# A change to a kernel

A Trainium2 kernel in raw Bass. Each change is traced through the code before it is run; then its result is given, and at the end why.

## The inputs

From the reference program:

~~~python
kernel_name = 'mk_xattn_ffn_d1_seqx_r8_8c7588'
~~~

The reference program's inputs, by name, type and shape:

~~~text
x: float32 [128, 64, 128]
ctx_1024: float32 [128, 64, 128]
L0_xattn_wq: float32 [128, 128]
L0_xattn_bq: float32 [128]
L0_xattn_wk: float32 [128, 128]
L0_xattn_bk: float32 [128]
L0_xattn_wv: float32 [128, 128]
L0_xattn_bv: float32 [128]
L0_xattn_wo: float32 [128, 128]
L0_xattn_bo: float32 [128]
L0_xattn_rel_emb: float32 [129, 8]
L0_ffn_w1s: float32 [128, 512]
L0_ffn_w2s: float32 [128, 512]
L0_ffn_w3s: float32 [512, 128]
L0_ffn_W1: float32 [8, 128, 512]
L0_ffn_W2: float32 [8, 128, 512]
L0_ffn_W3: float32 [8, 512, 128]
L0_ffn_Wg: float32 [128, 8]
~~~

## The kernel

This version passes the check below. Parts that the changes do not touch are left out, as marked.

~~~python
from contextlib import ExitStack
import concourse.bass as bass
from concourse import mybir
P = 128
F32 = mybir.dt.float32
I32 = mybir.dt.int32
ALU = mybir.AluOpType
ACT = mybir.ActivationFunctionType
AX = mybir.AxisListType.X
BATCHES, SEQ, DIM = 128, 64, 128
HEADS, HEAD = 16, 8
TOKENS = BATCHES * SEQ
TILES = TOKENS // P
GROUP_TILES = 4
GTOK = GROUP_TILES * P
GB = GTOK // SEQ
GROUPS = TOKENS // GTOK
QUADS, QH = HEADS // 4, 4
MAX_REL = 64
NREL = 2 * MAX_REL
INTER = 512
IC = INTER // P
EXPERTS = 8
RTILE = 256
ROUTED_TILES = TOKENS // RTILE + EXPERTS - 1
EPS = 1e-5
SCALE = float(HEAD) ** -0.5
POS_BANKS = 2 * SEQ // 4
def xattn_moe(nc, x, ctx_1024, wq, bq, wk, bk, wv, bv, wo, bo, rel_emb, w1s, w2s, w3s, W1, W2, W3, Wg, out):
    x_rows = x.rearrange("b s d -> (b s) d").rearrange("(n t p) d -> n p t d", t=GROUP_TILES, p=P)
    ctx_rows = ctx_1024.rearrange("b s d -> (b s) d").rearrange("(n t p) d -> n p t d", t=GROUP_TILES, p=P)
    out_rows = out.rearrange("b s d -> (b s) d").rearrange("(n t p) d -> n p t d", t=GROUP_TILES, p=P)
    q_d = nc.dram_tensor("q_scratch", [DIM, TOKENS], F32).ap()
    k_d = nc.dram_tensor("k_scratch", [DIM, TOKENS], F32).ap()
    v_d = nc.dram_tensor("v_scratch", [TOKENS, DIM], F32).ap()
    attn_d = nc.dram_tensor("attn_scratch", [QUADS, GROUPS, P, 2 * SEQ], F32).ap()
    sorted_x = nc.dram_tensor("sorted_x", [ROUTED_TILES * RTILE, DIM], F32).ap()
    sorted_y = nc.dram_tensor("sorted_y", [ROUTED_TILES * RTILE, DIM], F32).ap()
    v_groups = v_d.rearrange("(n t p) d -> n p t d", t=GROUP_TILES, p=P)
    v_keys = v_d.rearrange("(n b j) c -> n j b c", b=GB, j=SEQ)
    sorted_x_tiles = sorted_x.rearrange("(k t p) d -> k p t d", t=2, p=P)
    sorted_y_tiles = sorted_y.rearrange("(k t p) d -> k p t d", t=2, p=P)
    with ExitStack() as ctx:
        def sb(name, shape, dt=F32):
            return ctx.enter_context(nc.sbuf_tensor(name, shape, dt))
        def sem(name):
            return ctx.enter_context(nc.semaphore(name))
        ident = sb("ident", [P, P])
        ones = sb("ones", [P, 512])
        lower = sb("lower", [P, P])
        zero_row = sb("zero_row", [P, P])
        head_mask = sb("head_mask", [P, HEADS])
        quad_mask = sb("quad_mask", [P, QH])
        sum_heads = sb("sum_heads", [P, 2, 32])
        rel_rows = sb("rel_rows", [P, HEADS, HEAD])
        rel_t = sb("rel_t", [P, NREL])
        wq_s, wk_s, wv_s, wo_s = (sb(n, [DIM, DIM]) for n in ("wq_s", "wk_s", "wv_s", "wo_s"))
        wg_s = sb("wg_s", [DIM, P])
        bq_s, bk_s = sb("bq_s", [DIM, 1]), sb("bk_s", [DIM, 1])
        bv_s, bo_s = sb("bv_s", [P, DIM]), sb("bo_s", [P, DIM])
        w1s_s, w2s_s = sb("w1s_s", [DIM, INTER]), sb("w2s_s", [DIM, INTER])
        w3s_s = sb("w3s_s", [P, IC, DIM])
        expert_down = sb("expert_down", [P, EXPERTS])
        tile_starts = sb("tile_starts", [P, TOKENS // RTILE])
        tile_numbers = sb("tile_numbers", [P, ROUTED_TILES])
        big = sb("big", [P, 3 * TOKENS])
        pos_t = big[:, 0:2 * TOKENS].rearrange("p (r t) -> p r t", r=2)
        q_pos = big[:, 2 * TOKENS:3 * TOKENS].rearrange("p (i b) -> p i b", i=SEQ)
        acc = big[:, 0:TOKENS]
        xn2 = big[:, TOKENS:2 * TOKENS]
        xn2_t = big[:, 2 * TOKENS:3 * TOKENS]
        work = sb("work", [P, 10240])
        def ring(at, n, size):
            return work[:, at:at + n * size].rearrange("p (s f) -> p s f", s=n)
        x_in, ctx_in, xn = ring(0, 2, GTOK), ring(1024, 2, GTOK), ring(2048, 2, GTOK)
        xn_t, ctx_t = ring(3072, 2, GTOK), ring(4096, 2, GTOK)
        q_out, k_out, v_out = ring(5120, 2, GTOK), ring(6144, 2, GTOK), ring(7168, 2, GTOK)
        k_exp = ring(0, 2, 4 * GTOK)
        prob = ring(4096, 2, 2 * GTOK)
        prob_t = ring(6144, 2, 2 * GTOK)
        ln_stats = sb("ln_stats", [P, GROUP_TILES, 6])
        ln_mv = sb("ln_mv", [P, GROUP_TILES, 2])
        ln_std = sb("ln_std", [P, GROUP_TILES])
        ln_rstd = sb("ln_rstd", [P, GROUP_TILES])
        eps_s = sb("eps_s", [P, 1])
        wait_word = sb("wait_word", [P, 1])
        parity = sb("parity", [P, 2])
        rel_win = sb("rel_win", [P, 2, NREL, 2])
        pos_g = sb("pos_g", [P, 2, 2, GTOK])
        q_g = sb("q_g", [P, 2, GTOK])
        k_g = sb("k_g", [P, 2, GTOK])
        v_g = sb("v_g", [P, 2, GB, 32])
        v_exp = sb("v_exp", [P, 2, GB, 2, 32])
        row_max = sb("row_max", [P, 2, GROUP_TILES * 2, 2])
        den_r = sb("den_r", [P, 2, 2 * SEQ])
        attn_o = sb("attn_o", [P, 2, 2 * SEQ])
        x_in3, xb, xn3 = ring(0, 2, GTOK), ring(1024, 2, GTOK), ring(2048, 2, GTOK)
        attn_in = ring(3072, 2, GTOK)
        xn3_t = ring(4096, 2, GTOK)
        logits = work[:, 5120:5120 + 512].rearrange("p (t e) -> p t e", e=EXPERTS)
        hit = work[:, 5632:6144].rearrange("p (t e) -> p t e", e=EXPERTS)
        chosen = work[:, 6144:6656].rearrange("p (e t) -> p e t", e=EXPERTS)
        seen = work[:, 6656:7168].rearrange("p (e t) -> p e t", e=EXPERTS)
        place = work[:, 7168:7680].rearrange("p (e t) -> p e t", e=EXPERTS)
        starts_hit = work[:, 7680:7936].rearrange("p (e k) -> p e k", e=EXPERTS)
        tiles_hit = work[:, 7936:7936 + ROUTED_TILES * EXPERTS].rearrange("p (k e) -> p k e", e=EXPERTS)
        best = sb("best", [P, TILES])
        rank = sb("rank", [P, TILES])
        count = sb("count", [P, EXPERTS])
        total = sb("total", [P, EXPERTS])
        n_tiles = sb("n_tiles", [P, EXPERTS])
        tiles_end = sb("tiles_end", [P, EXPERTS])
        base = sb("base", [P, EXPERTS])
        row_f = sb("row_f", [P, TILES])
        row_i = sb("row_i", [P, TILES], I32)
        expert_f = sb("expert_f", [P, ROUTED_TILES])
        expert_i = sb("expert_i", [P, ROUTED_TILES], I32)
        gate = ring(0, 2, GTOK)
        hidden_t = ring(1024, 2, IC * GTOK)
        rhidden_t = ring(5120, 3, IC * RTILE)
        rx_t = ring(8192, 3, RTILE)
        rx = sb("rx", [P, 3, RTILE])
        ry = sb("ry", [P, 3, RTILE])
        rw1, rw2, rw3 = (sb(n, [P, 3, INTER]) for n in ("rw1", "rw2", "rw3"))
        y_in = ring(0, 2, GTOK)
        ps = ctx.enter_context(nc.psum_tensor("ps", [P, 8, 512], F32))
        eps_made, sums_made = sem("eps_made"), sem("sums_made")
        consts_made, idents_made = sem("consts_made"), sem("idents_made")
        weights_loaded, zeros_stored = sem("weights_loaded"), sem("zeros_stored")
        rel_transposed, rel_copied = sem("rel_transposed"), sem("rel_copied")
        qkv_weights_loaded = sem("qkv_weights_loaded")
        ctx_loaded = [sem(f"ctx_loaded{s}") for s in range(2)]
        in_loaded = [sem(f"in_loaded{s}") for s in range(2)]
        stats_done, mv_done, std_done, rstd_done, ln_done = (sem(n) for n in (
            "stats_done", "mv_done", "std_done", "rstd_done", "ln_done"))
        in_transposed, xn_t_copied, ctx_t_copied = sem("in_transposed"), sem("xn_t_copied"), sem("ctx_t_copied")
        q_projected, k_projected, v_projected = sem("q_projected"), sem("k_projected"), sem("v_projected")
        q_copied, k_copied, v_copied, q_turned = sem("q_copied"), sem("k_copied"), sem("v_copied"), sem("q_turned")
        qkv_stored = [sem(f"qkv_stored{s}") for s in range(2)]
        window_made, pos_made = sem("window_made"), sem("pos_made")
        pos_copied_act, pos_copied_dve = sem("pos_copied_act"), sem("pos_copied_dve")
        posq_loaded = [sem(f"posq_loaded{s}") for s in range(2)]
        k_loaded = [sem(f"k_loaded{s}") for s in range(2)]
        v_loaded = [sem(f"v_loaded{s}") for s in range(2)]
        k_expanded, k_expanded_act, v_expanded = sem("k_expanded"), sem("k_expanded_act"), sem("v_expanded")
        scored, maxed, shifted, exped = sem("scored"), sem("maxed"), sem("shifted"), sem("exped")
        prob_turned, prob_t_copied = sem("prob_turned"), sem("prob_t_copied")
        attended, den_inverted, normed = sem("attended"), sem("den_inverted"), sem("normed")
        attn_stored = [sem(f"attn_stored{s}") for s in range(2)]
        res_loaded = [sem(f"res_loaded{s}") for s in range(2)]
        biased, o_projected, x2_done = sem("biased"), sem("o_projected"), sem("x2_done")
        stats2, mv2, std2, rstd2, ln2 = (sem(n) for n in ("stats2", "mv2", "std2", "rstd2", "ln2"))
        xn3_kept, xn3_turned, xn3_t_copied = sem("xn3_kept"), sem("xn3_turned"), sem("xn3_t_copied")
        logit_made, logit_copied = sem("logit_made"), sem("logit_copied")
        route_step, ranked, routed, scattered = sem("route_step"), sem("ranked"), sem("routed"), sem("scattered")
        up_made, gated, hidden_made = sem("up_made"), sem("gated"), sem("hidden_made")
        down_made, added = sem("down_made"), sem("added")
        tile_loaded = [sem(f"tile_loaded{s}") for s in range(3)]
        rx_turned, rx_t_copied = sem("rx_turned"), sem("rx_t_copied")
        r_up_made, r_gated, r_hidden_made = sem("r_up_made"), sem("r_gated"), sem("r_hidden_made")
        r_down_made, ry_copied = sem("r_down_made"), sem("ry_copied")
        ry_stored = [sem(f"ry_stored{s}") for s in range(3)]
        y_gathered = [sem(f"y_gathered{s}") for s in range(2)]
        summed, out_stored = sem("summed"), sem("out_stored")
        N_QKV_WEIGHTS, N_WEIGHTS = 6, 9
        block = ctx.enter_context(nc.Block())
        def pairs(eng, step, first, last):
            with eng.Fori(0, (last - first) // 2) as m:
                for par in range(2):
                    step(m * 2 + (first + par), (first + par) % 2)
        def triples(eng, step, first, last):
            with eng.Fori(0, (last - first) // 3) as m:
                for par in range(3):
                    step(m * 3 + (first + par), (first + par) % 3)
        def early(n, depth=2):
            return isinstance(n, int) and n < depth
        def first_use(quad, n):
            return isinstance(quad, int) and early(n)
        def quads(eng, body):
            body(0)
            with eng.Fori(0, QUADS - 1) as m:
                body(m + 1)
        def round_of(n, slot, depth=2):
            return (n - slot) // depth + 1
        @block.sync
        def _(sp):
            def load_in(n, s):
                if not early(n):
                    sp.wait_ge(ln_done, n - 1)
                sp.dma_start(x_in[:, s, :].rearrange("p (t d) -> p t d", d=DIM), x_rows[n]).then_inc(in_loaded[s], 16)
                if not early(n):
                    sp.wait_ge(in_transposed, n - 1)
                sp.dma_start(ctx_in[:, s, :].rearrange("p (t d) -> p t d", d=DIM), ctx_rows[n]).then_inc(ctx_loaded[s], 16)
# ... lines 194 to 207 left out
            for h in range(0, HEADS, 4):
                sp.dma_start(rel_rows[:, h:h + 4, :],
                             rel_emb[1:NREL + 1, :].rearrange("r (a d) -> r a d", a=1).to_broadcast([NREL, 4, HEAD]),
                             ).then_inc(weights_loaded, 16)
            pairs(sp, load_in, 2, GROUPS)
            sp.wait_ge(consts_made, 1)
            sp.dma_start(wg_s[:, 0:EXPERTS], Wg).then_inc(zeros_stored, 16)
            sp.dma_start(sorted_x.rearrange("(t p) d -> p t d", p=P),
                         zero_row[:, :].rearrange("p (a d) -> p a d", a=1).to_broadcast([P, 2 * ROUTED_TILES, P]),
                         ).then_inc(zeros_stored, 16)
            for s in range(2):
                sp.wait_ge(qkv_stored[s], 48 * GROUPS // 2)
            def load_k(quad, n, s):
                if not first_use(quad, n):
                    sp.wait_ge(k_expanded, quad * GROUPS + n - 1)
                    sp.wait_ge(k_expanded_act, quad * GROUPS + n - 1)
                sp.dma_start(k_g[:, s, :], k_d[:, bass.ds(n * GTOK, GTOK)]).then_inc(k_loaded[s], 16)
            def load_q(quad, n, s):
                if not first_use(quad, n):
                    sp.wait_ge(scored, quad * GROUPS + n - 1)
                sp.dma_start(q_g[:, s, :], q_d[:, bass.ds(n * GTOK, GTOK)]).then_inc(posq_loaded[s], 16)
            def load_pos(n, s):
                sp.dma_start(pos_g[:, s, :, :], pos_t[:, :, bass.ds(n * GTOK, GTOK)]).then_inc(posq_loaded[s], 16)
            def load_v(quad, n, s):
                if not first_use(quad, n):
                    sp.wait_ge(v_expanded, quad * GROUPS + n - 1)
                for hp in range(2):
                    sp.dma_start(v_g[hp:P:2, s, :, :],
                                 v_keys[n][:, :, bass.ds(quad * 32, 32)]).then_inc(v_loaded[s], 16)
            def store_attn(quad, n, s):
                sp.wait_ge(normed, quad * GROUPS + n + 1)
                sp.dma_start(attn_d[quad, n], attn_o[:, s, :]).then_inc(attn_stored[s], 16)
            def attend_quad(quad):
# ... lines 241 to 258 left out
                def step(n, s):
                    load_k(quad, n, s)
                    load_q(quad, n, s)
                    load_pos(n, s)
                    load_v(quad, n, s)
                    store_attn(quad, n - 4, s)
                pairs(sp, step, 4, GROUPS)
            quads(sp, attend_quad)
            for n in range(GROUPS - 4, GROUPS):
# ... lines 268 to 270 left out
            def load_res(n, s):
                if not early(n):
                    sp.wait_ge(x2_done, n - 1)
                sp.dma_start(x_in3[:, s, :].rearrange("p (t d) -> p t d", d=DIM), x_rows[n]).then_inc(res_loaded[s], 16)
                for quad in range(QUADS):
                    sp.dma_start(attn_in[32 * quad:32 * quad + 32, s, :].rearrange("c (b t) -> c b t", b=4),
                                 attn_d[quad, n].rearrange("(b c) t -> c b t", b=4)).then_inc(res_loaded[s], 16)
            load_res(0, 0)
            load_res(1, 1)
            pairs(sp, load_res, 2, GROUPS)
            sp.wait_ge(routed, 1)
            sp.wait_ge(scattered, 16 * TILES)
            def load_tile(k, s):
                if not early(k, 3):
                    sp.wait_ge(r_down_made, k - 2)
                sp.dma_start(rx[:, s, :].rearrange("p (t d) -> p t d", d=DIM), sorted_x_tiles[k]).then_inc(tile_loaded[s], 16)
                e = sp.value_load(expert_i[0:1, bass.ds(k, 1)], min_val=0, max_val=EXPERTS - 1)
                sp.dma_start(rw1[:, s, :], W1[e]).then_inc(tile_loaded[s], 16)
                sp.dma_start(rw2[:, s, :], W2[e]).then_inc(tile_loaded[s], 16)
                sp.dma_start(rw3[:, s, :].rearrange("p (c d) -> p c d", d=DIM),
                             W3[e].rearrange("(c p) d -> p c d", p=P)).then_inc(tile_loaded[s], 16)
            def store_tile(k, s):
                sp.wait_ge(ry_copied, k + 1)
                sp.dma_start(sorted_y_tiles[k], ry[:, s, :].rearrange("p (t d) -> p t d", d=DIM)).then_inc(ry_stored[s], 16)
            for k in range(3):
                load_tile(k, k)
            def step(k, s):
                load_tile(k, s)
                store_tile(k - 3, s)
            triples(sp, step, 3, ROUTED_TILES)
            for k in range(ROUTED_TILES - 3, ROUTED_TILES):
                store_tile(k, k % 3)
            with sp.Fori(0, GROUPS) as n:
# ... lines 304 to 308 left out
        def _(pool):
# ... lines 310 to 326 left out
            pool.iota(tile_starts[:, :], pattern=[[RTILE, TOKENS // RTILE]], base=0, channel_multiplier=0,
                      allow_small_or_imprecise_dtypes=True).then_inc(idents_made, 1)
            pool.iota(tile_numbers[:, :], pattern=[[1, ROUTED_TILES]], base=0, channel_multiplier=0,
                      allow_small_or_imprecise_dtypes=True).then_inc(idents_made, 1)
            def turn_q(n, s):
                pool.wait_ge(q_copied, n + 1)
                pool.tensor_copy(q_pos[:, :, bass.ds(n * GB, GB)].rearrange("p i b -> p b i"),
                                 q_out[:, s, :].rearrange("p (b i) -> p b i", i=SEQ)).then_inc(q_turned, 1)
            pairs(pool, turn_q, 0, GROUPS)
            pool.wait_ge(sums_made, 5)
            def expand_v(g, s):
                pool.wait_ge(v_loaded[s], round_of(g, s) * 32)
                if not early(g):
                    pool.wait_ge(attended, g - 1)
                for pair in range(2):
                    last = pool.tensor_tensor(v_exp[:, s, :, pair, :], v_g[:, s, :, :],
                                              sum_heads[:, pair:pair + 1, :].to_broadcast([P, GB, 32]), ALU.mult)
                last.then_inc(v_expanded, 1)
            expand_v(0, 0)
            expand_v(1, 1)
            pairs(pool, expand_v, 2, QUADS * GROUPS)
            def stage3(n, s):
                pool.wait_ge(res_loaded[s], round_of(n, s) * (16 + 16 * QUADS))
                if not early(n):
                    pool.wait_ge(x2_done, n - 1)
                for t in range(GROUP_TILES):
                    last = pool.tensor_tensor(xb[:, s, t * DIM:(t + 1) * DIM], x_in3[:, s, t * DIM:(t + 1) * DIM],
                                              bo_s[:, :], ALU.add)
                last.then_inc(biased, 1)
            def keep_xn(n, s):
                pool.wait_ge(ln2, n + 1)
                pool.tensor_copy(xn2[:, bass.ds(n * GTOK, GTOK)], xn3[:, s, :]).then_inc(xn3_kept, 1)
            stage3(0, 0)
            stage3(1, 1)
            def step(n, s):
                keep_xn(n - 2, s)
                stage3(n, s)
            pairs(pool, step, 2, GROUPS)
            keep_xn(GROUPS - 2, 0)
            keep_xn(GROUPS - 1, 1)
            pool.wait_ge(routed, 1)
            pool.wait_ge(zeros_stored, 32)
            pool.wait_ge(xn3_kept, GROUPS)
            for t in range(TILES):
                pool.indirect_dma_start(
                    out=sorted_x, out_offset=bass.IndirectOffsetOnAxis(ap=row_i[:, t:t + 1], axis=0),
                    in_=xn2[:, t * P:(t + 1) * P], in_offset=None).then_inc(scattered, 16)
            for s in range(3):
                pool.wait_ge(ry_stored[s], 16 * (ROUTED_TILES // 3))
            pool.wait_ge(added, GROUPS)
            for n in range(GROUPS):
                s = n % 2
                if n >= 2:
                    pool.wait_ge(summed, n - 1)
                for t in range(GROUP_TILES):
                    tt = n * GROUP_TILES + t
                    pool.indirect_dma_start(
                        out=y_in[:, s, t * DIM:(t + 1) * DIM], out_offset=None, in_=sorted_y,
                        in_offset=bass.IndirectOffsetOnAxis(ap=row_i[:, tt:tt + 1], axis=0)).then_inc(y_gathered[s], 16)
        @block.scalar
        def _(act):
            act.wait_ge(qkv_weights_loaded, 16 * N_QKV_WEIGHTS)
            def deviation(n, var_done, done):
                act.wait_ge(var_done, n + 1)
                act.activation(ln_std[:, :], ln_mv[:, :, 1], ACT.Sqrt, bias=eps_s[:, 0:1]).then_inc(done, 1)
            def copy_in(n, s):
                act.wait_ge(in_transposed, n + 1)
                if not early(n):
                    act.wait_ge(v_projected, n - 1)
                act.activation(xn_t[:, s, :], ps[:, 0, :], ACT.Identity).then_inc(xn_t_copied, 1)
                act.activation(ctx_t[:, s, :], ps[:, 1, :], ACT.Identity).then_inc(ctx_t_copied, 1)
            def project(n, s):
                if not early(n):
                    act.wait_ge(qkv_stored[s], round_of(n, s) * 48 - 48)
                    act.wait_ge(q_turned, n - 1)
                act.wait_ge(q_projected, n + 1)
                act.activation(q_out[:, s, :], ps[:, 2, :], ACT.Identity, bias=bq_s[:, 0:1]).then_inc(q_copied, 1)
                act.wait_ge(k_projected, n + 1)
                act.activation(k_out[:, s, :], ps[:, 3, :], ACT.Identity, bias=bk_s[:, 0:1]).then_inc(k_copied, 1)
            def store_qkv(n, s):
                act.wait_ge(q_copied, n + 1)
                act.dma_start(q_d[:, bass.ds(n * GTOK, GTOK)], q_out[:, s, :]).then_inc(qkv_stored[s], 16)
                act.wait_ge(k_copied, n + 1)
                act.dma_start(k_d[:, bass.ds(n * GTOK, GTOK)], k_out[:, s, :]).then_inc(qkv_stored[s], 16)
                act.wait_ge(v_copied, n + 1)
                act.dma_start(v_groups[n], v_out[:, s, :].rearrange("p (t d) -> p t d", d=DIM)).then_inc(qkv_stored[s], 16)
            act.wait_ge(eps_made, 1)
            deviation(0, mv_done, std_done)
            copy_in(0, 0)
            deviation(1, mv_done, std_done)
            copy_in(1, 1)
            project(0, 0)
            def step(n, s):
                deviation(n, mv_done, std_done)
                store_qkv(n - 2, s)
                copy_in(n, s)
                project(n - 1, 1 - s)
            pairs(act, step, 2, GROUPS)
            store_qkv(GROUPS - 2, 0)
            project(GROUPS - 1, 1)
            store_qkv(GROUPS - 1, 1)
            def exp(quad, n, s):
                act.wait_ge(shifted, quad * GROUPS + n + 1)
                act.activation(prob[:, s, :], prob[:, s, :], ACT.Exp, scale=SCALE).then_inc(exped, 1)
            def copy_prob_t(quad, n, s):
                act.wait_ge(prob_turned, quad * GROUPS + n + 1)
                if not first_use(quad, n):
                    act.wait_ge(attended, quad * GROUPS + n - 1)
                act.activation(prob_t[:, s, :].rearrange("p (r t) -> p r t", r=2), ps[:, 4:6, :],
                               ACT.Identity).then_inc(prob_t_copied, 1)
            def expand_k(quad, n, s):
                act.wait_ge(k_loaded[s], (quad * (GROUPS // 2) + round_of(n, s)) * 16)
                if not first_use(quad, n):
                    act.wait_ge(scored, quad * GROUPS + n - 1)
                out = k_exp[:, s, :].rearrange("p (b r j h) -> p b r j h", r=2, j=SEQ, h=2)
                for h in range(2, QH):
                    last = act.activation(out[:, :, h // 2, :, h % 2],
                                          k_g[:, s, :].rearrange("p (b j) -> p b j", j=SEQ), ACT.Identity,
                                          scale=quad_mask[:, h:h + 1])
                last.then_inc(k_expanded_act, 1)
            def attend_quad(quad):
# ... lines 448 to 463 left out
                    if k == 22:
                        expand_k(quad, 1, 1)
                exp(quad, 0, 0)
                expand_k(quad, 2, 0)
                def step(n, s):
                    copy_prob_t(quad, n - 2, s)
                    exp(quad, n - 1, 1 - s)
                    expand_k(quad, n + 1, 1 - s)
                step(2, 0)
                step(3, 1)
                pairs(act, step, 4, GROUPS - 2)
                step(GROUPS - 2, 0)
                copy_prob_t(quad, GROUPS - 3, 1)
                exp(quad, GROUPS - 2, 0)
            quads(act, attend_quad)
            copy_prob_t(QUADS - 1, GROUPS - 2, 0)
            exp(QUADS - 1, GROUPS - 1, 1)
            copy_prob_t(QUADS - 1, GROUPS - 1, 1)
            def stage3(n, s):
                act.wait_ge(xn3_turned, n + 1)
                act.activation(xn2_t[:, bass.ds(n * GTOK, GTOK)], ps[:, 2 + s, :], ACT.Identity)
                if not early(n):
                    act.wait_ge(logit_made, n - 1)
                act.activation(xn3_t[:, s, :], ps[:, 2 + s, :], ACT.Identity).then_inc(xn3_t_copied, 1)
            deviation(0, mv2, std2)
            def step(n, s):
                deviation(n + 1, mv2, std2)
                stage3(n, s)
            step(0, 0)
            step(1, 1)
            pairs(act, step, 2, GROUPS - 2)
            step(GROUPS - 2, 0)
            stage3(GROUPS - 1, 1)
            def gelu(n, s):
                for c in range(IC):
                    act.wait_ge(up_made, n * IC + (c + 1))
                    if not (isinstance(n, int) and n == 0 and c < 2):
                        act.wait_ge(hidden_made, n * IC + (c - 1))
                    act.activation(gate[:, c % 2, :], ps[:, c % 2, :], ACT.Gelu).then_inc(gated, 1)
            gelu(0, 0)
            gelu(1, 1)
            pairs(act, gelu, 2, GROUPS)
            def expert(k, s):
                act.wait_ge(rx_turned, k + 1)
                if not early(k, 3):
                    act.wait_ge(r_up_made, (k - 2) * IC)
                act.activation(rx_t[:, s, :], ps[:, 6, 0:RTILE], ACT.Identity).then_inc(rx_t_copied, 1)
                for c in range(IC):
                    act.wait_ge(r_up_made, k * IC + (c + 1))
                    if not (isinstance(k, int) and k == 0 and c < 2):
                        act.wait_ge(r_hidden_made, k * IC + (c - 1))
                    act.activation(gate[:, c % 2, 0:RTILE], ps[:, c % 2, 0:RTILE], ACT.Gelu).then_inc(r_gated, 1)
            for k in range(3):
                expert(k, k)
            triples(act, expert, 3, ROUTED_TILES)
        @block.tensor
        def _(pe):
            pe.wait_ge(qkv_weights_loaded, 16 * N_QKV_WEIGHTS)
            pe.wait_ge(idents_made, 7)
            def turn_in(n, s):
                pe.wait_ge(ln_done, n + 1)
                pe.wait_ge(ctx_loaded[s], round_of(n, s) * 16)
                if not early(n, 1):
                    pe.wait_ge(xn_t_copied, n)
                    pe.wait_ge(ctx_t_copied, n)
                for t in range(GROUP_TILES):
                    pe.transpose(ps[:, 0, t * P:(t + 1) * P], xn[:, s, t * DIM:(t + 1) * DIM], ident[:, :])
                    last = pe.transpose(ps[:, 1, t * P:(t + 1) * P], ctx_in[:, s, t * DIM:(t + 1) * DIM], ident[:, :])
                last.then_inc(in_transposed, 1)
            def project(n, s):
                pe.wait_ge(xn_t_copied, n + 1)
                pe.wait_ge(ctx_t_copied, n + 1)
                if not early(n, 1):
                    pe.wait_ge(q_copied, n)
                    pe.wait_ge(k_copied, n)
                    pe.wait_ge(v_copied, n)
                pe.matmul(ps[:, 2, :], wq_s[:, :], xn_t[:, s, :], start=True, stop=True).then_inc(q_projected, 1)
                pe.matmul(ps[:, 3, :], wk_s[:, :], ctx_t[:, s, :], start=True, stop=True).then_inc(k_projected, 1)
                for t in range(GROUP_TILES):
                    last = pe.matmul(ps[:, 4, t * P:(t + 1) * P], ctx_t[:, s, t * P:(t + 1) * P], wv_s[:, :],
                                     start=True, stop=True)
                last.then_inc(v_projected, 1)
            turn_in(0, 0)
            def step(n, s):
                turn_in(n + 1, 1 - s)
                project(n, s)
            step(0, 0)
            step(1, 1)
            pairs(pe, step, 2, GROUPS - 2)
            step(GROUPS - 2, 0)
            project(GROUPS - 1, 1)
            pe.wait_ge(weights_loaded, 16 * N_WEIGHTS)
            pe.transpose(ps[:, 7, 0:P], rel_rows[:, :, :].rearrange("p h d -> p (h d)"), ident[:, :]).then_inc(rel_transposed, 1)
            pe.wait_ge(q_turned, GROUPS)
            pe.wait_ge(sums_made, 5)
            pe.wait_ge(v_copied, GROUPS)
            pe.wait_ge(k_copied, GROUPS)
# ... lines 561 to 579 left out
            def turn_prob(quad, n, s):
                g = quad * GROUPS + n
                pe.wait_ge(exped, g + 1)
                if not (first_use(quad, n) and n == 0):
                    pe.wait_ge(prob_t_copied, g)
                for pair in range(2):
                    for t in range(GROUP_TILES):
                        last = pe.transpose(ps[:, 4 + pair, t * P:(t + 1) * P],
                                            prob[:, s, t * 256 + pair * P:t * 256 + pair * P + P], ident[:, :])
                last.then_inc(prob_turned, 1)
# ... lines 590 to 609 left out
            def attend_quad(quad):
# ... lines 611 to 635 left out
                def step(n, s):
                    score(quad, n, s)
                    turn_prob(quad, n - 1, 1 - s)
                    attend(quad, n - 2, s)
                step(2, 0)
                step(3, 1)
                pairs(pe, step, 4, GROUPS)
            quads(pe, attend_quad)
            turn_prob(QUADS - 1, GROUPS - 1, 1)
# ... lines 645 to 648 left out
            def project_out(n, s):
                pe.wait_ge(res_loaded[s], round_of(n, s) * (16 + 16 * QUADS))
                if not early(n):
                    pe.wait_ge(x2_done, n - 1)
                for t in range(GROUP_TILES):
                    last = pe.matmul(ps[:, s, t * DIM:(t + 1) * DIM], attn_in[:, s, t * P:(t + 1) * P], wo_s[:, :],
                                     start=True, stop=True)
                last.then_inc(o_projected, 1)
            def turn_xn(n, s):
                pe.wait_ge(ln2, n + 1)
                if not early(n):
                    pe.wait_ge(xn3_t_copied, n - 1)
                for t in range(GROUP_TILES):
                    last = pe.transpose(ps[:, 2 + s, t * P:(t + 1) * P], xn3[:, s, t * DIM:(t + 1) * DIM], ident[:, :])
                last.then_inc(xn3_turned, 1)
            def make_logits(n, s):
                pe.wait_ge(xn3_t_copied, n + 1)
                if not early(n):
                    pe.wait_ge(logit_copied, n - 1)
                for t in range(GROUP_TILES):
                    last = pe.matmul(ps[:, 4 + s, t * P:(t + 1) * P], xn3_t[:, s, t * P:(t + 1) * P], wg_s[:, :],
                                     start=True, stop=True)
                last.then_inc(logit_made, 1)
            project_out(0, 0)
            project_out(1, 1)
            turn_xn(0, 0)
            def step(n, s):
                project_out(n, s)
                turn_xn(n - 1, 1 - s)
                make_logits(n - 2, s)
            step(2, 0)
            step(3, 1)
            pairs(pe, step, 4, GROUPS)
            turn_xn(GROUPS - 1, 1)
            make_logits(GROUPS - 2, 0)
            make_logits(GROUPS - 1, 1)
            pe.wait_ge(ranked, 1)
            pe.matmul(ps[:, 6, 0:EXPERTS], lower[:, :], count[:, :], start=True, stop=True)
            pe.matmul(ps[:, 7, 0:EXPERTS], ones[:, 0:P], count[:, :], start=True, stop=True).then_inc(ranked, 1)
            pe.wait_ge(logit_copied, GROUPS)
            def up(n):
                for c in range(IC):
                    if not (isinstance(n, int) and n == 0 and c < 2):
                        pe.wait_ge(hidden_made, n * IC + (c - 1))
                    xs = xn2_t[:, bass.ds(n * GTOK, GTOK)]
                    pe.matmul(ps[:, c % 2, :], w1s_s[:, c * P:(c + 1) * P], xs, start=True, stop=True)
                    pe.matmul(ps[:, 2 + c % 2, :], w2s_s[:, c * P:(c + 1) * P], xs, start=True, stop=True).then_inc(up_made, 1)
            def down(n, s):
                pe.wait_ge(hidden_made, n * IC + IC)
                if not early(n):
                    pe.wait_ge(added, n - 1)
                for t in range(GROUP_TILES):
                    for c in range(IC):
                        last = pe.matmul(ps[:, 4 + s, t * DIM:(t + 1) * DIM],
                                         hidden_t[:, s, c * GTOK + t * P:c * GTOK + (t + 1) * P], w3s_s[:, c, :],
                                         start=(c == 0), stop=(c == IC - 1))
                last.then_inc(down_made, 1)
            up(0)
            def step(n, s):
                up(n)
                down(n - 1, 1 - s)
            step(1, 1)
            pairs(pe, step, 2, GROUPS)
            down(GROUPS - 1, 1)
            def turn_tile(k, s):
                pe.wait_ge(tile_loaded[s], round_of(k, s, 3) * 64)
                if not early(k, 1):
                    pe.wait_ge(rx_t_copied, k)
                for t in range(2):
                    last = pe.transpose(ps[:, 6, t * P:(t + 1) * P], rx[:, s, t * DIM:(t + 1) * DIM], ident[:, :])
                last.then_inc(rx_turned, 1)
            def r_up(k, s, cs):
                for c in cs:
                    if c == 0:
                        pe.wait_ge(rx_t_copied, k + 1)
                    if not (isinstance(k, int) and k == 0 and c < 2):
                        pe.wait_ge(r_hidden_made, k * IC + (c - 1))
                    pe.matmul(ps[:, c % 2, 0:RTILE], rw1[:, s, c * P:(c + 1) * P], rx_t[:, s, :], start=True, stop=True)
                    pe.matmul(ps[:, 2 + c % 2, 0:RTILE], rw2[:, s, c * P:(c + 1) * P], rx_t[:, s, :],
                              start=True, stop=True).then_inc(r_up_made, 1)
            def r_down(k, s):
                pe.wait_ge(r_hidden_made, k * IC + IC)
                if not early(k, 1):
                    pe.wait_ge(ry_copied, k)
                for t in range(2):
                    for c in range(IC):
                        last = pe.matmul(ps[:, 4, t * DIM:(t + 1) * DIM],
                                         rhidden_t[:, s, c * RTILE + t * P:c * RTILE + (t + 1) * P],
                                         rw3[:, s, c * DIM:(c + 1) * DIM], start=(c == 0), stop=(c == IC - 1))
                last.then_inc(r_down_made, 1)
            pe.wait_ge(added, GROUPS)
            turn_tile(0, 0)
            r_up(0, 0, range(IC))
            turn_tile(1, 1)
            def step(k, s, last=False):
                r_up(k, s, (0, 1))
                r_down(k - 1, (s - 1) % 3)
                r_up(k, s, (2, 3))
                if not last:
                    turn_tile(k + 1, (s + 1) % 3)
            triples(pe, step, 1, ROUTED_TILES - 2)
            step(ROUTED_TILES - 2, 1)
            step(ROUTED_TILES - 1, 2, last=True)
            r_down(ROUTED_TILES - 1, 2)
        @block.vector
        def _(dve):
            dve.memset(eps_s[:, :], EPS).then_inc(eps_made, 1)
            dve.wait_ge(idents_made, 4)
            for hp in range(2):
                last = dve.tensor_reduce(parity[:, hp:hp + 1], ident[:, hp:P:2], AX, ALU.add)
            last.then_inc(sums_made, 1)
            dve.wait_ge(sums_made, 1)
            for h in range(QH):
                dve.tensor_scalar(sum_heads[:, h // 2, HEAD * h:HEAD * h + HEAD], ones[:, 0:HEAD], parity[:, h % 2:h % 2 + 1],
                                  None, ALU.mult).then_inc(sums_made, 1)
            def layer_norm(n, x_of, out_of, sems, before_write, between=lambda: None):
                stats, mv, std, rstd, done = sems
                dve.memset(wait_word[:, :], 0.0)
                for t in range(GROUP_TILES):
                    last = dve.bn_stats(ln_stats[:, t, :], x_of(t))
                last.then_inc(stats, 1)
                dve.wait_ge(stats, n + 1)
                dve.memset(wait_word[:, :], 0.0)
                for t in range(GROUP_TILES):
                    last = dve.bn_aggr(ln_mv[:, t, :], ln_stats[:, t, :])
                last.then_inc(mv, 1)
                between()
                dve.wait_ge(std, n + 1)
                dve.reciprocal(ln_rstd[:, :], ln_std[:, :]).then_inc(rstd, 1)
                dve.wait_ge(rstd, n + 1)
                before_write()
                for t in range(GROUP_TILES):
                    last = dve.tensor_scalar(out_of(t), x_of(t), ln_mv[:, t, 0:1], ln_rstd[:, t:t + 1],
                                             ALU.subtract, ALU.mult)
                last.then_inc(done, 1)
            def norm_in(n, s, between=lambda: None):
                dve.wait_ge(in_loaded[s], round_of(n, s) * 16)
                def free():
                    if not early(n):
                        dve.wait_ge(in_transposed, n - 1)
                layer_norm(n, lambda t: x_in[:, s, t * DIM:(t + 1) * DIM], lambda t: xn[:, s, t * DIM:(t + 1) * DIM],
                           (stats_done, mv_done, std_done, rstd_done, ln_done), free, between)
            def copy_v(n, s):
                dve.wait_ge(v_projected, n + 1)
                if not early(n):
                    dve.wait_ge(qkv_stored[s], round_of(n, s) * 48 - 48)
                dve.tensor_tensor(v_out[:, s, :].rearrange("p (t d) -> p t d", d=DIM),
                                  ps[:, 4, :].rearrange("p (t d) -> p t d", d=DIM),
                                  bv_s[:, :].rearrange("p (a d) -> p a d", a=1).to_broadcast([P, GROUP_TILES, DIM]),
                                  ALU.add).then_inc(v_copied, 1)
# ... lines 799 to 801 left out
            def step(n, s):
                norm_in(n, s, between=lambda: copy_v(n - 2, s))
            step(2, 0)
            step(3, 1)
            pairs(dve, step, 4, GROUPS)
            copy_v(GROUPS - 2, 0)
            copy_v(GROUPS - 1, 1)
# ... lines 809 to 811 left out
            def expand_k(quad, n, s):
                dve.wait_ge(k_loaded[s], (quad * (GROUPS // 2) + round_of(n, s)) * 16)
                if not first_use(quad, n):
                    dve.wait_ge(scored, quad * GROUPS + n - 1)
                out = k_exp[:, s, :].rearrange("p (b r j h) -> p b r j h", r=2, j=SEQ, h=2)
                for h in range(2):
                    last = dve.tensor_scalar(out[:, :, h // 2, :, h % 2], k_g[:, s, :].rearrange("p (b j) -> p b j", j=SEQ),
                                             quad_mask[:, h:h + 1], None, ALU.mult)
                last.then_inc(k_expanded, 1)
            def shift(quad, n, s):
                g = quad * GROUPS + n
                scores = ps[:, 2 * s:2 * s + 2, :].rearrange("p k (r j h) -> p (k r) j h", j=SEQ, h=2)
                dve.wait_ge(scored, g + 1)
                dve.tensor_reduce(row_max[:, s, :, :], scores.rearrange("p r j h -> p r h j"), AX, ALU.max).then_inc(maxed, 1)
                dve.wait_ge(maxed, g + 1)
                if not first_use(quad, n):
                    dve.wait_ge(prob_turned, g - 1)
                dve.tensor_tensor(prob[:, s, :].rearrange("p (r j h) -> p r j h", j=SEQ, h=2), scores,
                                  row_max[:, s, :, :].rearrange("p r (a h) -> p r a h", a=1).to_broadcast(
                                      [P, GROUP_TILES * 2, SEQ, 2]), ALU.subtract).then_inc(shifted, 1)
            def norm(quad, n, s):
                g = quad * GROUPS + n
                dve.wait_ge(attended, g + 1)
                dve.reciprocal(den_r[:, s, :], ps[:, 6 + s, P:2 * P]).then_inc(den_inverted, 1)
                dve.wait_ge(den_inverted, g + 1)
                if not first_use(quad, n):
                    dve.wait_ge(attn_stored[s], (quad * (GROUPS // 2) + round_of(n, s)) * 16 - 16)
                dve.tensor_tensor(attn_o[:, s, :], ps[:, 6 + s, 0:P], den_r[:, s, :], ALU.mult).then_inc(normed, 1)
            def attend_quad(quad):
# ... lines 841 to 869 left out
                def step(n, s):
                    expand_k(quad, n, s)
                    shift(quad, n - 1, 1 - s)
                    norm(quad, n - 3, 1 - s)
                step(3, 1)
                pairs(dve, step, 4, GROUPS)
            quads(dve, attend_quad)
            shift(QUADS - 1, GROUPS - 1, 1)
            for n in range(GROUPS - 3, GROUPS):
                norm(QUADS - 1, n, n % 2)
            def residual(n, s):
                dve.wait_ge(biased, n + 1)
                dve.wait_ge(o_projected, n + 1)
                dve.tensor_tensor(acc[:, bass.ds(n * GTOK, GTOK)], ps[:, s, :], xb[:, s, :], ALU.add).then_inc(x2_done, 1)
                dve.wait_ge(x2_done, n + 1)
                def free():
                    if not early(n):
                        dve.wait_ge(xn3_turned, n - 1)
                        dve.wait_ge(xn3_kept, n - 1)
                layer_norm(n, lambda t: acc[:, bass.ds(n * GTOK + t * DIM, DIM)],
                           lambda t: xn3[:, s, t * DIM:(t + 1) * DIM], (stats2, mv2, std2, rstd2, ln2), free)
            def keep_logits(n, s):
                dve.wait_ge(logit_made, n + 1)
                dve.tensor_copy(logits[:, bass.ds(n * GROUP_TILES, GROUP_TILES), :],
                                ps[:, 4 + s, :].rearrange("p (t e) -> p t e", t=GROUP_TILES)[:, :, 0:EXPERTS],
                                ).then_inc(logit_copied, 1)
# ... lines 896 to 898 left out
            def step(n, s):
                residual(n, s)
                keep_logits(n - 3, 1 - s)
            step(3, 1)
            pairs(dve, step, 4, GROUPS)
            for n in range(GROUPS - 3, GROUPS):
                keep_logits(n, n % 2)
            steps = [0]
            def then(ins):
                steps[0] += 1
                ins.then_inc(route_step, 1)
                dve.wait_ge(route_step, steps[0])
            def over_experts(a):
                return a.rearrange("p (t e) -> p t e", e=1).to_broadcast([P, TILES, EXPERTS])
# ... lines 913 to 924 left out
            dve.wait_ge(ranked, 2)
            then(dve.tensor_copy(total[:, :], ps[:, 7, 0:EXPERTS]))
            then(dve.tensor_tensor(starts_hit, total[:, :].rearrange("p (e k) -> p e k", k=1).to_broadcast(
                [P, EXPERTS, TOKENS // RTILE]), tile_starts[:, :].rearrange("p (e k) -> p e k", e=1).to_broadcast(
                [P, EXPERTS, TOKENS // RTILE]), ALU.is_gt))
            then(dve.tensor_reduce(n_tiles[:, :], starts_hit, AX, ALU.add))
            then(dve.tensor_tensor_scan(tiles_end[:, :], ones[:, 0:EXPERTS], n_tiles[:, :], 0.0, ALU.mult, ALU.add))
            then(dve.tensor_tensor(base[:, :], tiles_end[:, :], n_tiles[:, :], ALU.subtract))
            then(dve.tensor_scalar(base[:, :], base[:, :], float(RTILE), None, ALU.mult))
            then(dve.tensor_tensor(base[:, :], ps[:, 6, 0:EXPERTS], base[:, :], ALU.add))
            then(dve.tensor_tensor(base[:, 1:EXPERTS], base[:, 1:EXPERTS], seen[:, 0:EXPERTS - 1, TILES - 1], ALU.subtract))
            then(dve.scalar_tensor_tensor(out=place, in0=seen, scalar=-1.0,
                                          in1=base[:, :].rearrange("p (e t) -> p e t", t=1).to_broadcast([P, EXPERTS, TILES]),
                                          op0=ALU.add, op1=ALU.add))
            then(dve.tensor_tensor(place, place, chosen, ALU.mult))
            then(dve.tensor_reduce(row_f[:, :], place.rearrange("p e t -> p t e"), AX, ALU.add))
            then(dve.tensor_copy(row_i[:, :], row_f[:, :]))
            then(dve.tensor_tensor(tiles_hit, tiles_end[:, :].rearrange("p (k e) -> p k e", k=1).to_broadcast(
                [P, ROUTED_TILES, EXPERTS]), tile_numbers[:, :].rearrange("p (k e) -> p k e", e=1).to_broadcast(
                [P, ROUTED_TILES, EXPERTS]), ALU.is_le))
            then(dve.tensor_reduce(expert_f[:, :], tiles_hit, AX, ALU.add))
            then(dve.tensor_scalar(expert_f[:, :], expert_f[:, :], float(EXPERTS - 1), None, ALU.min))
            dve.tensor_copy(expert_i[:, :], expert_f[:, :]).then_inc(routed, 1)
            dve.wait_ge(xn3_kept, GROUPS)
            def hidden(n, s):
                for c in range(IC):
                    dve.wait_ge(gated, n * IC + (c + 1))
                    if c == 0 and not early(n):
                        dve.wait_ge(down_made, n - 1)
                    dve.tensor_tensor(hidden_t[:, s, c * GTOK:(c + 1) * GTOK], ps[:, 2 + c % 2, :], gate[:, c % 2, :],
                                      ALU.mult).then_inc(hidden_made, 1)
            def add_shared(n, s):
                dve.wait_ge(down_made, n + 1)
                rows = acc[:, bass.ds(n * GTOK, GTOK)]
                dve.tensor_tensor(rows, ps[:, 4 + s, :], rows, ALU.add).then_inc(added, 1)
            hidden(0, 0)
            hidden(1, 1)
            add_shared(0, 0)
            def step(n, s):
                hidden(n, s)
                add_shared(n - 1, 1 - s)
            pairs(dve, step, 2, GROUPS)
            add_shared(GROUPS - 1, 1)
            def r_hidden(k, s):
                for c in range(IC):
                    dve.wait_ge(r_gated, k * IC + (c + 1))
                    if c == 0 and not early(k, 3):
                        dve.wait_ge(r_down_made, k - 2)
                    dve.tensor_tensor(rhidden_t[:, s, c * RTILE:(c + 1) * RTILE], ps[:, 2 + c % 2, 0:RTILE],
                                      gate[:, c % 2, 0:RTILE], ALU.mult).then_inc(r_hidden_made, 1)
            def copy_y(k, s):
                dve.wait_ge(r_down_made, k + 1)
                if not early(k, 3):
                    dve.wait_ge(ry_stored[s], round_of(k, s, 3) * 16 - 16)
                dve.tensor_copy(ry[:, s, :], ps[:, 4, 0:RTILE]).then_inc(ry_copied, 1)
            r_hidden(0, 0)
            def step(k, s):
                r_hidden(k, s)
                copy_y(k - 1, (s - 1) % 3)
            step(1, 1)
            step(2, 2)
            step(3, 0)
            triples(dve, step, 4, ROUTED_TILES - 2)
            step(ROUTED_TILES - 2, 1)
            step(ROUTED_TILES - 1, 2)
            copy_y(ROUTED_TILES - 1, 2)
            def add_routed(n, s):
                dve.wait_ge(y_gathered[s], round_of(n, s) * (16 * GROUP_TILES))
                rows = acc[:, bass.ds(n * GTOK, GTOK)]
                dve.tensor_tensor(rows, rows, y_in[:, s, :], ALU.add).then_inc(summed, 1)
            pairs(dve, add_routed, 0, GROUPS)
_INS = ['x', 'ctx_1024', 'L0_xattn_wq', 'L0_xattn_bq', 'L0_xattn_wk', 'L0_xattn_bk', 'L0_xattn_wv', 'L0_xattn_bv',
        'L0_xattn_wo', 'L0_xattn_bo', 'L0_xattn_rel_emb', 'L0_ffn_w1s', 'L0_ffn_w2s', 'L0_ffn_w3s', 'L0_ffn_W1',
        'L0_ffn_W2', 'L0_ffn_W3', 'L0_ffn_Wg']
_OUTS = [((BATCHES, SEQ, DIM), 'float32')]
def kernel(**inputs):
    import numpy as _np
    import concourse.bacc as _bacc
    from concourse import mybir as _mybir
    from concourse.bass_utils import run_bass_kernel_spmd as _run
    nc = _bacc.Bacc("TRN2", target_bir_lowering=False, num_devices=1)
    arrays, args = {}, []
    for name in _INS:
        a = _np.ascontiguousarray(inputs[name])
        arrays[f"in_{name}_dram"] = a
        args.append(nc.dram_tensor(f"in_{name}_dram", a.shape, _mybir.dt.from_np(a.dtype), kind="ExternalInput").ap())
    for i, (shape, dtype) in enumerate(_OUTS):
        dt = _mybir.dt.from_np(_np.dtype(dtype))
        args.append(nc.dram_tensor(f"out_{i}_dram", shape, dt, kind="ExternalOutput").ap())
    xattn_moe(nc, *args)
    r = _run(nc, [arrays], core_ids=[0])
    got = tuple(r.results[0][f"out_{i}_dram"] for i in range(len(_OUTS)))
    return got[0]
~~~

## The check

Each version is built for the chip and then run in the instruction-level simulator with its race detector on. The run must end, and the outputs must be finite and agree with the reference within bounds. A version can fail by a data race, a semaphore race, a deadlock, NaN or inf, wrong values, a read of memory that it has not written, or a refusal by the build. The simulator fills memory that was never written with NaN and refuses most reads of bytes that still belong to an earlier tile. The race detector takes semaphore waits and drains, with what follows from them, as order. Queue order serves between TensorE's matmuls and transposes, except in the row-tile case below; on another engine it does not order a compute instruction's write after an earlier compute instruction's read, whatever the distance. It also counts as data races, when nothing orders them, two engines on one PSUM bank and 32-partition quadrant, reads included; two matmuls from different row tiles of one tiling mode into one bank and quadrant; and two Pool instructions in which different Q7 cores both read or both write the same 16 partitions, the cores being counted from each operand's start partition. A wait on an engine's compute instruction covers its earlier compute instructions. Most reads of SBUF or PSUM bytes last written under another tensor's name are refused, padding included.

## Change 1, to the kernel above

~~~diff
--- before.py
+++ after.py
@@ -26,6 +26,7 @@
 EPS = 1e-5
 SCALE = float(HEAD) ** -0.5
 POS_BANKS = 2 * SEQ // 4
+FRONT = GROUPS // 2
 def xattn_moe(nc, x, ctx_1024, wq, bq, wk, bk, wv, bv, wo, bo, rel_emb, w1s, w2s, w3s, W1, W2, W3, Wg, out):
     x_rows = x.rearrange("b s d -> (b s) d").rearrange("(n t p) d -> n p t d", t=GROUP_TILES, p=P)
     ctx_rows = ctx_1024.rearrange("b s d -> (b s) d").rearrange("(n t p) d -> n p t d", t=GROUP_TILES, p=P)
@@ -122,7 +123,7 @@
         rx = sb("rx", [P, 3, RTILE])
         ry = sb("ry", [P, 3, RTILE])
         rw1, rw2, rw3 = (sb(n, [P, 3, INTER]) for n in ("rw1", "rw2", "rw3"))
-        y_in = ring(0, 2, GTOK)
+        y_in = ring(8960, 2, GTOK)
         ps = ctx.enter_context(nc.psum_tensor("ps", [P, 8, 512], F32))
         eps_made, sums_made = sem("eps_made"), sem("sums_made")
         consts_made, idents_made = sem("consts_made"), sem("idents_made")
@@ -373,7 +374,6 @@
                     in_=xn2[:, t * P:(t + 1) * P], in_offset=None).then_inc(scattered, 16)
             for s in range(3):
                 pool.wait_ge(ry_stored[s], 16 * (ROUTED_TILES // 3))
-            pool.wait_ge(added, GROUPS)
             for n in range(GROUPS):
                 s = n % 2
                 if n >= 2:
@@ -502,7 +502,7 @@
                     act.activation(gate[:, c % 2, :], ps[:, c % 2, :], ACT.Gelu).then_inc(gated, 1)
             gelu(0, 0)
             gelu(1, 1)
-            pairs(act, gelu, 2, GROUPS)
+            pairs(act, gelu, 2, FRONT)
             def expert(k, s):
                 act.wait_ge(rx_turned, k + 1)
                 if not early(k, 3):
@@ -516,6 +516,7 @@
             for k in range(3):
                 expert(k, k)
             triples(act, expert, 3, ROUTED_TILES)
+            pairs(act, gelu, FRONT, GROUPS)
         @block.tensor
         def _(pe):
             pe.wait_ge(qkv_weights_loaded, 16 * N_QKV_WEIGHTS)
@@ -704,12 +705,12 @@
                                          start=(c == 0), stop=(c == IC - 1))
                 last.then_inc(down_made, 1)
             up(0)
-            def step(n, s):
+            def shared(n, s):
                 up(n)
                 down(n - 1, 1 - s)
-            step(1, 1)
-            pairs(pe, step, 2, GROUPS)
-            down(GROUPS - 1, 1)
+            shared(1, 1)
+            pairs(pe, shared, 2, FRONT)
+            down(FRONT - 1, 1)
             def turn_tile(k, s):
                 pe.wait_ge(tile_loaded[s], round_of(k, s, 3) * 64)
                 if not early(k, 1):
@@ -736,20 +737,25 @@
                                          rhidden_t[:, s, c * RTILE + t * P:c * RTILE + (t + 1) * P],
                                          rw3[:, s, c * DIM:(c + 1) * DIM], start=(c == 0), stop=(c == IC - 1))
                 last.then_inc(r_down_made, 1)
-            pe.wait_ge(added, GROUPS)
+            pe.wait_ge(added, FRONT)
             turn_tile(0, 0)
             r_up(0, 0, range(IC))
             turn_tile(1, 1)
             def step(k, s, last=False):
                 r_up(k, s, (0, 1))
                 r_down(k - 1, (s - 1) % 3)
-                r_up(k, s, (2, 3))
                 if not last:
                     turn_tile(k + 1, (s + 1) % 3)
+                r_up(k, s, (2, 3))
             triples(pe, step, 1, ROUTED_TILES - 2)
             step(ROUTED_TILES - 2, 1)
             step(ROUTED_TILES - 1, 2, last=True)
             r_down(ROUTED_TILES - 1, 2)
+            pe.wait_ge(ry_copied, ROUTED_TILES)
+            up(FRONT)
+            shared(FRONT + 1, 1)
+            pairs(pe, shared, FRONT + 2, GROUPS)
+            down(GROUPS - 1, 1)
         @block.vector
         def _(dve):
             dve.memset(eps_s[:, :], EPS).then_inc(eps_made, 1)
@@ -963,8 +969,8 @@
             def step(n, s):
                 hidden(n, s)
                 add_shared(n - 1, 1 - s)
-            pairs(dve, step, 2, GROUPS)
-            add_shared(GROUPS - 1, 1)
+            pairs(dve, step, 2, FRONT)
+            add_shared(FRONT - 1, 1)
             def r_hidden(k, s):
                 for c in range(IC):
                     dve.wait_ge(r_gated, k * IC + (c + 1))
@@ -992,7 +998,17 @@
                 dve.wait_ge(y_gathered[s], round_of(n, s) * (16 * GROUP_TILES))
                 rows = acc[:, bass.ds(n * GTOK, GTOK)]
                 dve.tensor_tensor(rows, rows, y_in[:, s, :], ALU.add).then_inc(summed, 1)
-            pairs(dve, add_routed, 0, GROUPS)
+            def step(n, s):
+                hidden(n, s)
+                add_shared(n - 1, 1 - s)
+                for k in range(2):
+                    add_routed(n * 2 - (2 * FRONT + 2 - k), k)
+            hidden(FRONT, 0)
+            step(FRONT + 1, 1)
+            pairs(dve, step, FRONT + 2, GROUPS)
+            add_shared(GROUPS - 1, 1)
+            add_routed(GROUPS - 2, 0)
+            add_routed(GROUPS - 1, 1)
 _INS = ['x', 'ctx_1024', 'L0_xattn_wq', 'L0_xattn_bq', 'L0_xattn_wk', 'L0_xattn_bk', 'L0_xattn_wv', 'L0_xattn_bv',
         'L0_xattn_wo', 'L0_xattn_bo', 'L0_xattn_rel_emb', 'L0_ffn_w1s', 'L0_ffn_w2s', 'L0_ffn_w3s', 'L0_ffn_W1',
         'L0_ffn_W2', 'L0_ffn_W3', 'L0_ffn_Wg']
~~~

### Trace

1. The hunks in order, with GROUPS = 16, IC = 4 and ROUTED_TILES = 39.
 - `FRONT = GROUPS // 2` gives 8.
 - `y_in` moves from `work` columns 0..1023 to 8960..9983.
 - Pool drops `pool.wait_ge(added, GROUPS)` before the gathers into `y_in`.
 - ACT splits `gelu`: groups 2..7, then the experts, then groups 8..15 (`gate`, banks 0 and 1, `up_made`, `hidden_made`, `gated`).
 - PE splits the shared expert as `shared`: groups 0..7 before the routed tiles (banks 0 to 5).
 - PE waits `added` for 8 instead of 16, moves `turn_tile(k + 1)` before `r_up(k, s, (2, 3))` (bank 6), and after the tiles waits `ry_copied` for 39 and runs groups 8..15.
 - DVE stops the first shared loop at FRONT, then runs groups 8..15 interleaved with `add_routed` (`acc`, `y_in`, `y_gathered`, `summed`).

2. Does the new `y_in` overlap anything live? `gate` is 0..1023, `hidden_t` 1024..5119, `rhidden_t` 5120..8191, `rx_t` = `ring(8192, 3, RTILE)` ends at 8959. `y_in` takes 8960..9983 of 10240. `tiles_hit` ends at 7936 + 312 = 8248, and `prob_t` at 8192. Nothing overlaps, the tensor name stays `work`, and the gathers write the bytes before `add_routed` reads them.

3. Are the gathers' sources ready without the `added` wait? `pool.wait_ge(ry_stored[s], 16 * (ROUTED_TILES // 3))` is 208 on each of three slots, which is all 39 stores. `row_i` is covered by `routed`. For slot reuse, gather n waits `summed` for n - 1, which is `add_routed(n - 2)`. The memory side of the removal closes. The removed wait also ordered DVE's `acc` updates against the later sums; that is taken up in step 8.

4. The front half, then the routed phase. `pairs(act, gelu, 2, FRONT)` makes 3 trips, as do PE and DVE. `down(FRONT - 1, 1)` and `add_shared(FRONT - 1, 1)` finish group 7. PE's `pe.wait_ge(added, FRONT)` comes after `add_shared(7)`, which follows all `hidden` and so all `gated`. Banks 0 to 5 and `gate` are therefore free for the tiles: ACT and DVE reach them through `r_up_made` and `r_gated`, which come after this wait.

5. The moved `turn_tile`. Can it deadlock or overwrite? At step k, `turn_tile(k + 1)` waits `rx_t_copied` for k + 1, already met because `r_up` at c = 0 waited for it. Its load waits `r_down_made` for k - 1, which is `r_down(k - 2)` from PE step k - 1. The SP queue stands at `store_tile(k - 3)`, needing `ry_copied` k - 2, which DVE gives in its step k - 2. ACT writes `rx_t` slot (k + 1) % 3 after `r_up_made` (k - 1) * 4, so `r_up(k - 2)` has read it. Tile k's `rw1` and `rw2` are replaced by `load_tile(k + 3)`, which waits `r_down_made` k + 1, issued in step k + 1 after the delayed `r_up`. At k = 38, `last=True` skips the turn. No cycle and no overwrite.

6. The back half on PE and ACT. `pe.wait_ge(ry_copied, ROUTED_TILES)` waits for `copy_y(38)`, which follows `r_hidden(38)` on DVE, and so ACT's gates. Banks 0 to 4 are free. `up(8)` waits `hidden_made` 31, 32, 33, 34; the first two hold from the front half (32), and 33 is `hidden(8)` c = 0. `down(8)` into bank 4 waits `added` 7; `down(9)` into bank 5 waits 8; `down(10)` waits 9, from `add_shared(8)`. `gelu(8)` c = 0 waits `up_made` 33, which follows PE's `ry_copied` wait, so `gate` is no longer read by `r_hidden`. `hidden(8)` waits `down_made` 7, so `hidden_t` slot 0 has been read by `down(6)`. All counts continue from the front.

7. The indices of `add_routed(n * 2 - (2 * FRONT + 2 - k), k)`. At n = 9: 0 and 1. At n = 10: 2 and 3. At n = 13: 8 and 9. At n = 15: 12 and 13. The tail adds 14 and 15, so each group is summed once. The slot k matches the parity, and `round_of(2, 0)` = 2 waits for 128 on `y_gathered[0]`, which is right. Gather 2 needs `summed` 1, from n = 9. No deadlock.

8. Is each `add_shared(n)` ordered before `add_routed(n)` on the same `acc` columns? Both instructions read and write `rows`. Before the change, every gather came after Pool's `added` wait for 16, so the `y_gathered` wait carried this order. Now the only link is gather n's wait on `summed` n - 1, meaning `add_routed(n - 2)` has completed, with DVE's earlier instructions covered.
 - n below 8: PE's `added` wait for 8 leads through the tiles and `ry_stored` to the gathers. Closed.
 - n = 8: `add_shared(8)` is in step 9; gather 8 waits `summed` 7, from `add_routed(6)` in step 12. Closed.
 - n = 12: `add_shared(12)` is in step 13; gather 12 waits `summed` 11, from `add_routed(10)` in step 14. Closed.
 - n = 13: `add_shared(13)` opens the tail of step 14; gather 13 waits `summed` 12, from `add_routed(11)` later in that step. Closed.
 - n = 14: `add_shared(14)` is in step 15; gather 14 waits `summed` 13, from `add_routed(12)` after it in that step. Closed.
 - n = 15: the DVE queue is `add_routed(12)`, `add_routed(13)`, `add_shared(15)`, `add_routed(14)`, `add_routed(15)`. Gather 15 waits `summed` 14, which is `add_routed(13)`, issued before `add_shared(15)`. It can land before `add_shared(15)` has run.

9. Does anything else order group 15? After `add_shared(15)`, DVE waits only on `y_gathered[0]` (512) and `y_gathered[1]` (512). Gather 14 needs `summed` 13 and gather 15 needs 14, both earlier than `add_shared(15)`. Its increment makes `added` 16, and no remaining line waits for it: PE's largest is 14, in `down(15)`. SP's left-out output store cannot hold back a DVE instruction.
 So `add_shared(15)` reads and writes `acc` columns 7680..8191, and `add_routed(15)` reads and writes the same columns with only `add_routed(14)` between. The Trainium skill's VectorE page says that its DRAIN does not make a same-engine read-after-write safe and that one intervening DVE op removed the measured staleness, so values would probably be right. The detector, however, does not let DVE queue order place a write after an earlier read at any distance, and here the write in `add_routed(15)` follows the read of `rows` in `add_shared(15)`. This is an unordered pair on every schedule.

10. Weighing. Space, PSUM, counts and termination hold. One fault is found: group 15's two updates of `acc` lost the order that Pool's removed `added` wait gave, while groups 0 to 14 keep it through other chains. No earlier failure appears. The forecast is a data race on `acc`, between `add_shared(GROUPS - 1, 1)` and `add_routed(GROUPS - 1, 1)`.

Verdict before the run: it fails with a data race (chance of passing: 7 in 100).

### Result

The version failed with a data race.

~~~text
RaceCondition: Single-core race (core 0)
READ(big) without proper synchronization with prior op WRITE(big) which is DVE instruction #1316, but this READ is only synchronized with DVE instructions through #1315.
Prior Instruction I-5455 : DVE TensorTensor wait:S[down_made]>=16 out=[dt.float32@big_set+7680:[[24576, 128], [1, 512]]] in=[dt.float32@ps_set+2560:[[4096, 128], [1, 512]], dt.float32@big_set+7680:[[24576, 128], [1, 512]]] op=AluOpType.add  update:S[added]++1
Current Instruction I-5459 : DVE TensorTensor wait:S[y_gathered1]>=512 out=[dt.float32@big_set+7680:[[24576, 128], [1, 512]]] in=[dt.float32@big_set+7680:[[24576, 128], [1, 512]], dt.float32@work_set+9472:[[10240, 128], [1, 512]]] op=AluOpType.add  update:S[summed]++1
~~~

## Trying a fix

Steps 8 and 9 found this fault: prior I-5455 is `add_shared(15)` (`down_made` >= 16, `added`++), current I-5459 is `add_routed(15)` (`y_gathered1` >= 512), both at `big` +7680. DVE must wait for `added` 16 before that read; the tail needs it only once.

~~~diff
--- before.py
+++ after.py
@@ -1008,4 +1008,5 @@
             pairs(dve, step, FRONT + 2, GROUPS)
             add_shared(GROUPS - 1, 1)
+            dve.wait_ge(added, GROUPS)
             add_routed(GROUPS - 2, 0)
             add_routed(GROUPS - 1, 1)
~~~

`add_shared(15)` raises `added` to 16 on completion, and its own wait, `down_made` 16, is met without the later sums, so the new wait cannot deadlock. It covers both the read and the write of columns 7680..8191. No count changes. Groups 0 to 14 keep their chains through `summed`. What remains is the output store in left-out lines, which likely waits for `summed`, unchanged in order. A hidden second fault seems unlikely. Chance of passing: 93 in 100.

The patched version passed the check.

The run confirms that waiting for `added` 16 on DVE closes the pair under the detector; the patched version was not run on a chip. It cures the fault. It also holds back `add_routed(14)`, which does not need that wait; just before `add_routed(GROUPS - 1, 1)` would do. "Groups 0 to 14 keep their chains through `summed`" is false for groups 0 and 1, whose gathers wait for no `summed`: PE's `added` wait for 8 serves there. Groups 2 to 7 have both chains. The output store's wait was guessed from left-out lines.

## Why change 1 failed

The deciding rule, that semaphore waits and drains make order, is the check's; the message shows it applied to a DVE read after a DVE write. Pool's `pool.wait_ge(added, GROUPS)` carried that order before the change. The Trainium skill's VectorE page reports that one intervening DVE op removed the measured staleness, and `add_routed(14)` intervenes, so a chip would likely come through unharmed; this kernel on a chip is not run.

The trace in hindsight. Step 8 decided it, and its finding holds: gather 15's wait is supplied ahead of `add_shared(15)`. Its sentence that the only link is gather n's wait on `summed` is too wide: its own first bullet gives PE's `added` wait for the groups below 8. Step 9, that no later line waits for `added` 16, holds too; PE's largest is 14.

Recounted and agreeing: 208 per `ry_stored` slot, 512 on each `y_gathered`, columns 7680 to 8191, and the indices 12 and 13 at n = 15. Step 8 lists only some groups; 9, 10 and 11 also close, through `summed` 8, 9 and 10.

Step 9 argued from the detector's write-after-read rule, while the message names the read after the write in the same two instructions. The result settles that one intervening DVE instruction does not satisfy the detector. The patched version passed with the missing wait alone.

To carry over. When a wait is removed, list every order it also carried, such as between two read-modify-writes of one buffer on the same engine, and trace the replacement chain where the pipeline's lag is shortest, here at the last group.
